# A change to a kernel

A Trainium2 kernel in raw Bass. Each change is traced through the code before it is run; then its result is given, and at the end why.

## The inputs

From the reference program:

~~~python
kernel_name = 'mk_xattn_seq_d2_seqx_r8_8b004c'
~~~

The reference program's inputs, by name, type and shape:

~~~text
x: float32 [4, 256, 160]
ctx_2048: float32 [4, 1601, 256]
fside_Bx4x4_0: float32 [4, 4, 4]
fside_S_0: float32 [256]
L0_xattn_w_q: float32 [160, 160]
L0_xattn_w_k: float32 [256, 160]
L0_xattn_w_v: float32 [256, 160]
L0_xattn_w_k_ip: float32 [256, 160]
L0_xattn_w_v_ip: float32 [256, 160]
L0_xattn_w_out: float32 [160, 160]
L0_xattn_b_out: float32 [160]
L1_xattn_W_q: float32 [160, 160]
L1_xattn_W_k: float32 [256, 160]
L1_xattn_W_v: float32 [256, 160]
L1_xattn_W_k_ip: float32 [256, 160]
L1_xattn_W_v_ip: float32 [256, 160]
L1_xattn_W_out: float32 [160, 160]
L1_xattn_b_out: float32 [160]
~~~

## The kernel

This version passes the check below. Parts that the changes do not touch are left out, as marked.

~~~python
from contextlib import ExitStack
import numpy as np
import concourse.bass as bass
from concourse import mybir
F32 = mybir.dt.float32
BF16 = mybir.dt.bfloat16
F16 = mybir.dt.float16
U32 = mybir.dt.uint32
ALU = mybir.AluOpType
ACT = mybir.ActivationFunctionType
AX = mybir.AxisListType
P = 128
B, S, D, C = 4, 256, 160, 256
H, DH = 20, 8
TOK = 1601
IP = (8, 4)
TXT = (TOK - IP[0], TOK - IP[1])
NT = (TOK + P - 1) // P
NPAD = NT * P
NK = 1600
PAIRS = H // 2
G = B * PAIRS
NH = S // P
U = B * NH
VW = 13
KROWS = 96
Q_PART = (0, 0, 0, 1, 1, 2)
K_RUNS = ((0, 3), (3, 2), (5, 1))
SCALE = float(DH) ** -0.5
EPS = 1e-12
NEG = -10000.0
SEM_SCALE = 0.5
SHIFT = (0.0, 14 * float(np.log(2.0)) / SCALE)
KSEG = ((0, 0, 128, 0, 0), (1, 0, 32, 0, 16), (1, 32, 96, 1, 0), (2, 0, 64, 1, 12))
def build(nc, x, ctx_in, bbox, spatial, w, consts, out):
    top = ExitStack()
    with top:
        def sbuf(name, shape, dt, stack=top):
            return stack.enter_context(nc.sbuf_tensor(name, shape, dt))
        KS = [nc.dram_tensor(f"k_parts_{l}", [B * H, 3, DH, NK], BF16).ap() for l in range(2)]
        QS = [nc.dram_tensor(f"q_parts_{l}", [B * H, 6, DH, S], BF16).ap() for l in range(2)]
        VS = [nc.dram_tensor(f"v_cols_{l}", [G, P, NT * 2 * VW], F32).ap() for l in range(2)]
        ps_x = top.enter_context(nc.psum_tensor("ps_x", [P, 2, 512], F32))
        ps_y = top.enter_context(nc.psum_tensor("ps_y", [P, 2, 512], F32))
        ps_t = top.enter_context(nc.psum_tensor("ps_t", [P, 2, 512], F32))
        ps_v = top.enter_context(nc.psum_tensor("ps_v", [P, 512], F32))
        ps_n = top.enter_context(nc.psum_tensor("ps_n", [P, 512], F32))
        banks = [ps_x[:, 0], ps_x[:, 1], ps_y[:, 0], ps_y[:, 1], ps_t[:, 0], ps_t[:, 1], ps_v[:, :], ps_n[:, :]]
        K = dict(
            ident=sbuf("ident", [P, P], F32), identb=sbuf("identb", [P, P], BF16), fold=sbuf("fold", [P, 2 * VW], F32),
            xq=sbuf("xq", [P, U, D], F32),
            qT0=sbuf("qT0", [P, U * P], F32), qT1=sbuf("qT1", [D - P, U * P], F32),
            ipT=sbuf("ipT", [P, 2, B, IP[0]], F32),
            eh=sbuf("eh", [P, B, NT, C], F16), el=sbuf("el", [P, B, NT, C], F16),
            einv=sbuf("einv", [P, B], F32),
            res=sbuf("res", [P, G, NH, 2 * VW], F32),
            n2=sbuf("n2", [P, G, 4], F32),
        )
        prepare(nc, K, banks, ctx_in, x, w, consts, KS, VS)
        queries(nc, K, 0, banks, w["wq"][0], QS[0])
        attend(nc, K, 0, KS[0], QS[0], VS[0], ps_x, ps_y, ps_t, ps_v, ps_n)
        close(nc, K, 0, banks, w, consts, bbox, spatial, None)
        queries(nc, K, 1, banks, w["wq"][1], QS[1])
        attend(nc, K, 1, KS[1], QS[1], VS[1], ps_x, ps_y, ps_t, ps_v, ps_n)
        close(nc, K, 1, banks, w, consts, bbox, spatial, out)
SLOT = (0, 2, 4, 5, 6, 7, 8, 9)
ITEM_AT = ({1: (4,), 3: (5,), 4: (6,), 6: (7,), 8: (8,), 9: (9,)}, {1: (4,), 3: (5,), 4: (6,), 5: (7,), 7: (8,), 8: (9,)})
def prepare(nc, K, banks, ctx_in, x, w, consts, KS, VS):
    with ExitStack() as st:
        def sbuf(name, shape, dt):
            return st.enter_context(nc.sbuf_tensor(name, shape, dt))
        def sem(name):
            return st.enter_context(nc.semaphore(name))
        LAST = TOK - P * (NT - 1)
        TR, KI, KC = (NT + 1) // 2, 12, 400
        e32 = sbuf("e32", [P, NT, C], F32)
        ctxT = sbuf("ctxT", [P, 2, NPAD], F32)
        kp = sbuf("kp", [P, 3, 3, NK], BF16)
        rem = sbuf("rem", [P, 2, KC], F32)
# ... lines 80 to 85 left out
        pool_init = sem("pool_init")
# ... lines 87 to 91 left out
        amax_done, amax_all, bits = sem("amax_done"), sem("amax_all"), sem("bits")
        eh_done, el_done = sem("eh_done"), sem("el_done")
        def fills(b, n):
            return 4 * b + n // 8 + 1
        with nc.Block() as block:
            @block.sync
            def _(sp):
                sp.dma_start(K["ident"][:], consts["ident"]).then_inc(const_in, 16)
                sp.dma_start(K["fold"][:], consts["fold"]).then_inc(const_in, 16)
                sp.wait_ge(init, 1)
                def load(b):
                    src = ctx_in[b] if isinstance(b, int) else ctx_in[bass.ds(b, 1)].rearrange("a t c -> (a t) c")
                    sp.dma_start(e32[:, 0:NT - 1, :], src[0:P * (NT - 1)].rearrange("(t p) c -> p t c", p=P)).then_inc(ctx_loaded, 16)
                    sp.dma_start(e32[0:LAST, NT - 1, :], src[P * (NT - 1):TOK]).then_inc(ctx_loaded, 16)
                def send(b):
                    for m, r0, rows, l, h0 in KSEG:
                        sp.wait_ge(k2_done, KI * b + 4 * (m + 1))
                        sp.wait_ge(init, 1)
                        for part in range(3):
                            dst = KS[l][bass.ds(b * H + h0, rows // DH), part]
                            sp.dma_start(dst, kp[r0:r0 + rows, m, part, :]).then_inc(k_sent, 16)
                    sp.wait_ge(freed[7], fills(b, 31))
                    sp.wait_ge(init, 1)
                    for l in range(2):
                        dst = VS[l][bass.ds(b * PAIRS, PAIRS)].rearrange("g p n -> p g n")
                        sp.dma_start(dst, vaug[:, l * PAIRS:(l + 1) * PAIRS].rearrange("p g t i n -> p g (t i n)")).then_inc(v_sent, 16)
                load(0)
                for l in range(2):
                    sp.dma_start(wk[:, :, l * D:(l + 1) * D], w["wk"][l].rearrange("(c p) n -> p c n", p=P)).then_inc(weights_in, 16)
                    sp.dma_start(wv[:, :, l * D:(l + 1) * D], w["wv"][l].rearrange("(c p) n -> p c n", p=P)).then_inc(weights_in, 16)
                sp.dma_start(K["xq"][:], x.rearrange("b (h p) c -> p (b h) c", p=P)).then_inc(const_in, 16)
                def turn(b):
                    sp.wait_ge(el_done, 2 * b)
                    sp.wait_ge(freed[TR - 1], fills(b - 1, TR - 1))
                    sp.wait_ge(init, 1)
                    load(b)
                    send(b - 1)
                turn(1)
                with sp.Fori(2, B, 1) as b:
                    turn(b)
                send(B - 1)
                sp.wait_ge(const_in, 48)
                sp.wait_ge(k_sent, 16 * 3 * len(KSEG) * B)
                sp.wait_ge(v_sent, 16 * 2 * B)
            @block.tensor
            def _(pe):
                pe.wait_ge(const_in, 48)
                pe.wait_ge(weights_in, 64)
                def batch(b, first):
                    def bank(n):
                        if n >= 8 or not first:
                            pe.wait_ge(freed[n % 8], fills(b, n) - 1)
                        return banks[n % 8]
                    pe.wait_ge(ctx_loaded, 32 * (b + 1))
                    for n in range(TR):
                        ps = bank(n)
                        for t in range(2 * n, min(2 * n + 2, NT)):
                            for c in range(2):
                                at = ((t % 2) * 2 + c) * P
                                last = pe.transpose(ps[:, at:at + P], e32[:, t, c * P:(c + 1) * P], K["ident"][:])
                        last.then_inc(filled[n % 8], 1)
                    for n in range(TR):
                        pe.wait_ge(freed[n], fills(b, n))
                    for n in range(KI):
                        m, kc = n // 4, n % 4
                        rows = min(P, 2 * D - m * P)
                        ps = bank(TR + n)
                        for c in range(2):
                            last = pe.matmul(ps[0:rows, 0:KC], wk[:, c, m * P:m * P + rows],
                                             ctxT[:, c, kc * KC:(kc + 1) * KC], start=(c == 0), stop=(c == 1))
                        last.then_inc(filled[(TR + n) % 8], 1)
                    pe.wait_ge(ip_done, 2 * (b + 1))
                    for t in range(NT):
                        n = TR + KI + t
                        ps = bank(n)
                        for c in range(2):
                            last = pe.matmul(ps[:, 0:2 * D + IP[1]], ctxT[:, c, t * P:(t + 1) * P], wv[:, c, :],
                                             start=(c == 0), stop=(c == 1))
                        last.then_inc(filled[n % 8], 1)
                batch(0, True)
                with pe.Fori(1, B, 1) as b:
                    batch(b, False)
            def copy_transposed(eng, copy, b, n):
                nt = 2 if n < TR - 1 else 1
                eng.wait_ge(filled[n], fills(b, n))
                src = banks[n][:, 0:nt * 2 * P].rearrange("p (t c q) -> p c t q", t=nt, c=2)
                dst = ctxT[:, :, 2 * n * P:(2 * n + nt) * P].rearrange("p c (t q) -> p c t q", t=nt)
                copy(dst, src).then_inc(freed[n], 1)
            @block.scalar
            def _(act):
                def batch(b, first):
                    for n in (1, 3, 5):
                        copy_transposed(act, nc.scalar.copy, b, n)
                    if not first:
                        act.wait_ge(k_sent, 16 * 3 * len(KSEG) * b)
                    for n in range(KI):
                        m, kc = n // 4, n % 4
                        rows = min(P, 2 * D - m * P)
                        act.wait_ge(filled[(TR + n) % 8], fills(b, TR + n))
                        nc.scalar.copy(kp[0:rows, m, 0, kc * KC:(kc + 1) * KC], banks[(TR + n) % 8][0:rows, 0:KC]).then_inc(k0_done, 1)
                        if n == 3:
                            act.wait_ge(bits, 4 * (b + 1))
                            scale = ebits[:, 2:3].bitcast(F32)
                            act.wait_ge(init, 3)
                            for t0, t1, rows in ((0, NT - 1, P), (NT - 1, NT, TXT[1] - P * (NT - 1))):
                                dst = K["eh"][0:rows, b, t0:t1, :] if isinstance(b, int) else K["eh"][0:rows, bass.ds(b, 1), t0:t1, :].rearrange("p b t c -> p (b t) c")
                                nc.scalar.activation(dst, e32[0:rows, t0:t1, :], ACT.Copy, scale=scale[0:rows]).then_inc(eh_done, 1)
                    act.wait_ge(pool_init, 4)
                    if not first:
                        act.wait_ge(v_sent, 16 * 2 * b)
                    for t in range(NT):
                        n = TR + KI + t
                        act.wait_ge(filled[n % 8], fills(b, n))
                        for l in range(2):
                            rows = min(P, TXT[l] - t * P)
                            nc.scalar.copy(vaug[0:rows, l * PAIRS:(l + 1) * PAIRS, t, :, 0:DH],
                                           banks[n % 8][0:rows, l * D:(l + 1) * D].rearrange("p (g i d) -> p g i d", g=PAIRS, i=2))
                        rows = min(P, TXT[1] - t * P)
                        dots = banks[n % 8][0:rows, 2 * D:2 * D + IP[1]].unsqueeze(1).unsqueeze(1)
                        nc.scalar.copy(vaug[0:rows, PAIRS:2 * PAIRS, t, :, DH + 1:VW],
                                       dots.to_broadcast([rows, PAIRS, 2, IP[1]])).then_inc(freed[n % 8], 1)
                batch(0, True)
                with act.Fori(1, B, 1) as b:
                    batch(b, False)
            @block.gpsimd
            def _(pool):
                nc.gpsimd.memset(vaug[:], 0.0).then_inc(pool_init, 1)
                pool.wait_ge(pool_init, 1)
                for l in range(2):
                    rows = TXT[l] - P * (NT - 1)
                    ones = vaug[:, l * PAIRS:(l + 1) * PAIRS, :, :, DH]
                    nc.gpsimd.memset(ones[:, :, 0:NT - 1], 1.0)
                    last = nc.gpsimd.memset(ones[0:rows, :, NT - 1], 1.0)
                last.then_inc(pool_init, 3)
                def batch(b):
                    pool.wait_ge(amax_done, b + 1)
                    nc.gpsimd.partition_all_reduce(amax[:, 1:2], amax[:, 0:1], P, bass.bass_isa.ReduceOp.max).then_inc(amax_all, 1)
                for b in range(B):
                    batch(b)
            @block.vector
            def _(dve):
                nc.vector.memset(e32[64:P, NT - 1, :], 0.0).then_inc(init, 1)
                nc.vector.memset(K["eh"][:, :, NT - 1, :], 0.0).then_inc(init, 1)
                nc.vector.memset(K["el"][:, :, NT - 1, :], 0.0).then_inc(init, 1)
                dve.wait_ge(init, 3)
                dve.wait_ge(const_in, 48)
                nc.vector.tensor_copy(K["identb"][:], K["ident"][:]).then_inc(init, 1)
                dve.wait_ge(init, 4)
                def batch(b, first):
                    for n in (0, 2, 4, 6):
                        copy_transposed(dve, nc.vector.tensor_copy, b, n)
# ... lines 243 to 249 left out
                    for n in range(KI):
# ... lines 251 to 262 left out
                        if n == 1:
                            dve.wait_ge(amax_all, b + 1)
                            if not first:
                                dve.wait_ge(el_done, 2 * b)
                            e = ebits[:, 0:1]
                            nc.vector.tensor_scalar(e, amax[:, 1:2].bitcast(U32), 23, None, ALU.logical_shift_right).then_inc(bits, 1)
                            dve.wait_ge(bits, 4 * b + 1)
                            nc.vector.tensor_scalar(e, e, 15, None, ALU.max).then_inc(bits, 1)
                            dve.wait_ge(bits, 4 * b + 2)
                            nc.vector.tensor_scalar(ebits[:, 1:2], e, -1, 268, ALU.mult, ALU.add)
                            nc.vector.tensor_scalar(ebits[:, 3:4], e, -14, None, ALU.add).then_inc(bits, 1)
                            dve.wait_ge(bits, 4 * b + 3)
                            einv = K["einv"][:, b:b + 1] if isinstance(b, int) else K["einv"][:, bass.ds(b, 1)]
                            nc.vector.tensor_scalar(einv.bitcast(U32), ebits[:, 3:4], 23, None, ALU.logical_shift_left)
                            nc.vector.tensor_scalar(ebits[:, 2:3], ebits[:, 1:2], 23, None, ALU.logical_shift_left).then_inc(bits, 1)
                            dve.wait_ge(bits, 4 * b + 4)
                        if n in (5, 6):
# ... lines 280 to 287 left out
def queries(nc, K, layer, banks, wq, QS):
    with ExitStack() as st:
        def sbuf(name, shape, dt):
            return st.enter_context(nc.sbuf_tensor(f"{name}_{layer}", shape, dt))
        def sem(name):
            return st.enter_context(nc.semaphore(f"{name}_{layer}"))
# ... lines 294 to 301 left out
        with nc.Block() as block:
            @block.sync
            def _(sp):
                sp.dma_start(w0[:], wq[0:P]).then_inc(w_in, 16)
                sp.dma_start(w1[:], wq[P:D]).then_inc(w_in, 16)
                for m in range(2):
                    sp.wait_ge(cut[m], 4)
                with sp.Fori(0, B, 1) as b:
                    for m in range(2):
                        h0, nh = ((0, P // DH), (P // DH, R1 // DH))[m]
                        for j, part in enumerate(Q_PART):
                            dst = QS[bass.ds(b * H + h0, nh), j]
                            sp.dma_start(dst, parts[m][:, part, bass.ds(b * S, S)]).then_inc(sent, 16)
                sp.wait_ge(sent, 16 * 12 * B)
            @block.tensor
            def _(pe):
                for u in range(U):
                    pe.transpose(banks[u // 4][:, (u % 4) * P:(u % 4 + 1) * P], K["xq"][:, u, 0:P], K["ident"][:])
                    last = pe.transpose(banks[2 + u // 4][0:R1, (u % 4) * P:(u % 4 + 1) * P], K["xq"][:, u, P:D], K["ident"][:])
                last.then_inc(turned, 1)
                pe.wait_ge(w_in, 32)
                pe.wait_ge(xT_done, 4)
                for n in range(2):
                    for m, (c0, c1) in enumerate(((0, P), (P, D))):
                        ps = banks[4 + 2 * m + n][0:c1 - c0, :]
                        pe.matmul(ps, w0[:, c0:c1], xT0[:, n * 512:(n + 1) * 512], start=True, stop=False)
                        pe.matmul(ps, w1[:, c0:c1], xT1[:, n * 512:(n + 1) * 512], start=False, stop=True).then_inc(made, 1)
            @block.scalar
            def _(act):
                act.wait_ge(turned, 1)
                for n in range(2):
                    nc.scalar.copy(xT0[:, n * 512:(n + 1) * 512], banks[n]).then_inc(xT_done, 1)
                act.wait_ge(made, 4)
                for n in range(2):
                    nc.scalar.copy(K["qT0"][:, n * 512:(n + 1) * 512], banks[4 + n]).then_inc(q_done, 1)
                for n in range(2):
                    nc.scalar.copy(K["qT1"][:, n * 512:(n + 1) * 512], banks[6 + n][0:R1, :]).then_inc(q_done, 1)
            def cut_parts(eng, m, q):
                steps = cut[m]
# ... lines 341 to 348 left out
            def _(dve):
                dve.wait_ge(turned, 1)
                for n in range(2):
                    nc.vector.tensor_copy(xT1[:, n * 512:(n + 1) * 512], banks[2 + n][0:R1, :]).then_inc(xT_done, 1)
                dve.wait_ge(q_done, 2)
                cut_parts(nc.vector, 0, K["qT0"][:])
                dve.wait_ge(q_done, 4)
                cut_parts(nc.vector, 1, K["qT1"][:])
def attend(nc, K, layer, KS, QS, VS, ps_x, ps_y, ps_t, ps_v, ps_n):
    with ExitStack() as st:
        def sbuf(name, shape, dt):
            return st.enter_context(nc.sbuf_tensor(f"{name}_{layer}", shape, dt))
        def sem(name):
            return st.enter_context(nc.semaphore(f"{name}_{layer}"))
        NV = TXT[layer]
        RING = 4
        CUT = ((NV + 1) // 2, NV // 2)
        kb = sbuf("kb", [P, RING, NPAD], BF16)
        qb = sbuf("qb", [P, RING, 2 * S], BF16)
        vb = sbuf("vb", [P, 2, NT, 2, VW], F32)
        pe32 = sbuf("pe32", [P, 2, NT, 2 * S], F32)
        if layer:
            ph = sbuf("ph", [P, 2, NT, 2 * S], F16)
            pl = sbuf("pl", [P, 2, NT, 2 * S], F16)
            junk = sbuf("junk", [P, 2, S], F32)
        acc = sbuf("acc", [P, 2, S], F32)
        mx = sbuf("mx", [P, 2, 8], F32)
        mm = sbuf("mm", [P, 2, 4], F32)
        mn = sbuf("mn", [P, 2, 4], F32)
        shift = sbuf("shift", [P, 4], F32)
        mp = sbuf("mp", [P, 2, 4, 2], BF16)
        ready = sem("ready")
        kq_loaded = [sem(f"kq_loaded_{n}") for n in range(RING)]
        v_loaded = [sem(f"v_loaded_{n}") for n in range(2)]
        chunk_made, chunk_max = sem("chunk_made"), sem("chunk_max")
        m1, m2, m3, m_parts = sem("m1"), sem("m2"), sem("m3"), sem("m_parts")
        m_turned, m_rows = sem("m_turned"), sem("m_rows")
        st_made, exp_done = sem("st_made"), sem("exp_done")
        acc_made, acc_out, turned, turned_out = sem("acc_made"), sem("acc_out"), sem("turned"), sem("turned_out")
        if layer:
            half_done, low_done, norm_made, norm_out = sem("half_done"), sem("low_done"), sem("norm_made"), sem("norm_out")
        HALVES = (NT + 1) // 2
        def at_least(eng, semaphore, value):
            if not isinstance(value, int) or value > 0:
                eng.wait_ge(semaphore, value)
        def uses(k, o, n):
            return (4 // n) * k + o // n + 1
        def steps(eng, step):
            for s in range(-1, 2):
                step(0, s)
            with eng.Fori(0, (G - 4) // 4, 1) as k:
                for o in range(2, 6):
                    step(k, o)
            for s in range(G - 2, G + 2):
                step(0, s)
        def has(k, o, d):
            return not isinstance(k, int) or 0 <= o + d < G
        with nc.Block() as block:
            @block.sync
            def _(sp):
                sp.wait_ge(ready, 3)
                def load(k, o):
                    s, n = 4 * k + o, o % RING
                    if not isinstance(s, int) or s >= RING:
                        sp.wait_ge(st_made, NT * (s - RING + 1))
                        sp.wait_ge(ready, 3)
                    for i in range(2):
                        for j, parts in K_RUNS:
                            src = KS[bass.ds(2 * s + i, 1), 0:parts, :, 0:NV].rearrange("h j d k -> (h j d) k")
                            r0 = 48 * i + DH * j
                            sp.dma_start(kb[r0:r0 + DH * parts, n, 0:NV], src).then_inc(kq_loaded[n], 16)
                        src = QS[bass.ds(2 * s + i, 1)].rearrange("h j d q -> (h j d) q")
                        sp.dma_start(qb[48 * i:48 * i + 48, n, i * S:(i + 1) * S], src).then_inc(kq_loaded[n], 16)
                def load_v(k, o):
                    s = 4 * k + o
                    if not isinstance(s, int) or s >= 2:
                        sp.wait_ge(acc_made, s - 1)
                        sp.wait_ge(ready, 3)
                    src = VS[bass.ds(s, 1)].rearrange("g p n -> (g p) n")
                    sp.dma_start(vb[:, o % 2].rearrange("p t i n -> p (t i n)"), src).then_inc(v_loaded[o % 2], 16)
                for s in range(RING):
                    load(0, s)
                    if s:
                        load_v(0, s - 1)
                with sp.Fori(1, G // 4, 1) as k:
                    for o in range(4):
                        load(k, o)
                        load_v(k, o - 1)
                load_v(0, G - 1)
            @block.tensor
            def _(pe):
                pe.wait_ge(ready, 4)
                def scores(k, o, c):
                    if not has(k, o, 1):
                        return
                    n = (o + 1) % RING
                    hh, e = c // 2, c % 2
                    if c == 0:
                        pe.wait_ge(kq_loaded[n], 128 * uses(k, o + 1, RING))
                    ps = (ps_x, ps_y)[SLOT[c] % 2]
                    k0, k1 = (0, CUT[0]) if e == 0 else (CUT[0], NV)
                    for a in range(k0, k1, 512):
                        z = min(a + 512, k1)
                        last = pe.matmul(ps[:, (a - k0) // 512, 0:z - a], qb[0:KROWS, n, hh * P:(hh + 1) * P],
                                         kb[0:KROWS, n, a:z], start=True, stop=True)
                    last.then_inc(chunk_made, 1)
                def turn_max(k, o):
                    if not has(k, o, 0):
                        return
                    s = 4 * k + o
                    pe.wait_ge(m_parts, s + 1)
                    for hh in range(4):
                        last = pe.matmul(ps_y[KROWS:KROWS + 2, 0, hh * P:(hh + 1) * P], mp[:, o % 2, hh, :], K["identb"][:],
                                         start=True, stop=True)
                    last.then_inc(m_turned, 1)
                def turn_result(k, o):
                    if not has(k, o, -2):
                        return
                    s = 4 * k + o
                    pe.wait_ge(acc_out, s - 1)
                    for h in range(NH):
                        last = pe.matmul(ps_y[:, 0, 32 * h:32 * h + 2 * VW], acc[:, o % 2, h * P:(h + 1) * P], K["fold"][:],
                                         start=True, stop=True)
                    last.then_inc(turned, 1)
                def item(k, o, n):
                    s = 4 * k + o
                    if n == 0 and has(k, o, 1):
                        at_least(pe, chunk_max, 8 * s + 7)
                    if n == 1 and has(k, o, 0):
                        at_least(pe, chunk_max, 8 * s + 8)
                    if n == 2 and has(k, o, 1):
                        at_least(pe, chunk_max, 8 * (s + 1) + 1)
                    if n == 3 and has(k, o, -2):
                        at_least(pe, m_rows, s + 1) if has(k, o, 0) else at_least(pe, turned_out, s - 2)
                    if n in (4, 6, 7, 8, 9) and has(k, o, 1):
                        at_least(pe, chunk_max, 8 * (s + 1) + (2 if n == 4 else n - 3))
                    if n == 5 and has(k, o, 1):
                        at_least(pe, m_rows, s + 1) if has(k, o, 0) else None
                        at_least(pe, turned_out, s - 1) if has(k, o, -2) else None
                    if n == 1:
                        turn_max(k, o)
                    elif n == 3:
                        turn_result(k, o)
                    else:
                        scores(k, o, SLOT.index(n))
                def exponents(k, o, t):
                    if not has(k, o, 0):
                        return
                    s, n = 4 * k + o, o % RING
                    if t == 0:
                        pe.wait_ge(m_rows, s + 1)
                    at_least(pe, exp_done, NT * s + t - 1)
                    pe.matmul(ps_t[:, (o + t) % 2, :], kb[0:KROWS + 2, n, t * P:(t + 1) * P], qb[0:KROWS + 2, n, :],
                              start=True, stop=True).then_inc(st_made, 1)
                def products(k, o, tiles):
                    if not has(k, o, -1):
                        return
                    s, n = 4 * k + o, (o - 1) % 2
                    if tiles[0] == 0:
                        at_least(pe, acc_out, s - 1)
                        pe.wait_ge(v_loaded[n], 16 * uses(k, o - 1, 2))
                    pe.wait_ge(exp_done, NT * (s - 1) + tiles[-1] + 1)
                    for i in range(2):
                        for t in tiles:
                            r0 = 32 * (2 * i + t % 2)
                            last = pe.matmul(ps_v[r0:r0 + VW, 0:S], vb[:, n, t, i, :], pe32[:, n, t, i * S:(i + 1) * S],
                                             start=(t < 2), stop=(t >= NT - 2))
                    if tiles[-1] == NT - 1:
                        last.then_inc(acc_made, 1)
                def norm_unit(k, o, q):
                    s, n = 4 * k + o, (o - 1) % 2
                    hh, t = q // NT, q % NT
                    if t == 0:
                        at_least(pe, norm_out, 4 * (s - 1) + hh)
                    if hh == 0:
                        pe.wait_ge(low_done, HALVES * (s - 1) + t // 2 + 1)
                    b = batch_of
                    hi, lo = ph[:, n, t, hh * P:(hh + 1) * P], pl[:, n, t, hh * P:(hh + 1) * P]
                    eh, el = b("eh", t), b("el", t)
                    pe.matmul(ps_n[:, 0:C], hi, eh, start=(t == 0), stop=False)
                    pe.matmul(ps_n[:, 0:C], hi, el, start=False, stop=False)
                    last = pe.matmul(ps_n[:, 0:C], lo, eh, start=False, stop=(t == NT - 1))
                    if t == NT - 1:
                        last.then_inc(norm_made, 1)
                batch_of = None
                def step(k, o):
                    nonlocal batch_of
                    s = 4 * k + o
                    if layer and has(k, o, -1):
                        if isinstance(s, int):
                            bb = (s - 1) // PAIRS
                            batch_of = lambda name, t: K[name][:, bb, t, :]
                        else:
                            bb = pe.snap((s - 1) // PAIRS)
                            batch_of = lambda name, t: K[name][:, bass.ds(bb, 1), t, :].rearrange("p b c -> p (b c)")
                    for n in range(4):
                        item(k, o, n)
                    for t in range(NT):
                        units = range(4 * t, 4 * t + 4) if layer and has(k, o, -1) else ()
                        before = [q for q in units if q // NT != (4 * t + 3) // NT]
                        for q in before:
                            norm_unit(k, o, q)
                        exponents(k, o, t)
                        for n in ITEM_AT[layer].get(t, ()):
                            item(k, o, n)
                        if t % 2 == 1:
                            products(k, o, (t - 1, t))
                        elif t == NT - 1:
                            products(k, o, (t,))
                        for q in units:
                            if q not in before:
                                norm_unit(k, o, q)
                steps(pe, step)
            @block.scalar
            def _(act):
                def step(k, o):
                    s = 4 * k + o
                    n = o % RING
                    def square(d, hh):
                        if not layer or not has(k, o, d):
                            return
                        act.wait_ge(norm_made, 4 * (s + d) + hh + 1)
                        g = 4 * (s + d) + hh
                        dst = K["n2"][:].rearrange("p g h -> p (g h)")
                        dst = dst[:, g:g + 1] if isinstance(g, int) else dst[:, bass.ds(g, 1)]
                        if not isinstance(g, int) or g >= 2:
                            act.wait_ge(norm_out, g - 1)
                        nc.scalar.activation(junk[:, hh % 2, :], ps_n[:, 0:C], ACT.Square, accum_out=dst).then_inc(norm_out, 1)
                    square(-2, 3)
                    if has(k, o, 0):
                        act.wait_ge(m_turned, s + 1)
                        nc.scalar.copy(qb[KROWS:KROWS + 2, n, :], ps_y[KROWS:KROWS + 2, 0, :]).then_inc(m_rows, 1)
                    for t in range(NT):
                        if t in (3, 6, 9):
                            square(-1, t // 3 - 1)
                        if has(k, o, 0):
                            if t == 0 and (not isinstance(s, int) or s >= 2):
                                act.wait_ge(acc_made, s - 1)
                                if layer:
                                    act.wait_ge(low_done, HALVES * (s - 1))
                                    act.wait_ge(norm_made, 4 * (s - 1))
                            act.wait_ge(st_made, NT * s + t + 1)
                            nc.scalar.activation(pe32[:, o % 2, t, :], ps_t[:, (o + t) % 2, :], ACT.Exp, scale=SCALE).then_inc(exp_done, 1)
                            if layer and (t % 2 == 1 or t == NT - 1):
                                t0 = t - t % 2
                                act.wait_ge(exp_done, NT * s + t + 1)
                                nc.scalar.copy(ph[:, o % 2, t0:t + 1, :], pe32[:, o % 2, t0:t + 1, :]).then_inc(half_done, 1)
                        if t == 2 and has(k, o, -2):
                            act.wait_ge(turned, s - 1)
                            dst = K["res"][:, s - 2] if isinstance(s, int) else K["res"][:, bass.ds(s - 2, 1)].rearrange("p g h n -> p (g h) n")
                            src = ps_y[:, 0, 0:32 * NH].rearrange("p (h n) -> p h n", h=NH)[:, :, 0:2 * VW]
                            nc.scalar.copy(dst, src).then_inc(turned_out, 1)
                steps(act, step)
            @block.gpsimd
            def _(pool):
                nc.gpsimd.memset(shift[:], SHIFT[layer])
                nc.gpsimd.memset(kb[:], 0.0).then_inc(ready, 1)
                nc.gpsimd.memset(qb[:], 0.0).then_inc(ready, 1)
                pool.wait_ge(ready, 3)
                nc.gpsimd.memset(kb[KROWS:KROWS + 2, :, 0:NV], 1.0).then_inc(ready, 1)
                def step(k, o):
                    if not has(k, o, 1):
                        return
                    s, n = 4 * k + o + 1, (o + 1) % 2
                    pool.wait_ge(m1, s + 1)
                    nc.gpsimd.tensor_tensor(mn[:, n], mm[:, n], shift[:], ALU.add).then_inc(m2, 1)
                    if not isinstance(s, int) or s >= 2:
                        pool.wait_ge(m_turned, s - 1)
                    nc.gpsimd.tensor_tensor(mp[:, n, :, 0], mm[:, n], shift[:], ALU.add).then_inc(m3, 1)
                    pool.wait_ge(m2, s + 1)
                    pool.wait_ge(m3, s + 1)
                    nc.gpsimd.tensor_tensor(mp[:, n, :, 1], mn[:, n], mp[:, n, :, 0], ALU.subtract).then_inc(m_parts, 1)
                steps(pool, step)
            @block.vector
            def _(dve):
                nc.vector.memset(ps_v[:], 0.0).then_inc(ready, 1)
                def step(k, o):
                    s = 4 * k + o
                    def chunk(c):
                        if not has(k, o, 1):
                            return
                        if c == 0 and (not isinstance(s, int) or s >= 1):
                            dve.wait_ge(m1, s)
                        dve.wait_ge(chunk_made, 8 * (s + 1) + c + 1)
                        w = CUT[c % 2]
                        src = (ps_x, ps_y)[SLOT[c] % 2][:].rearrange("p a b -> p (a b)")[:, 0:w]
                        nc.vector.tensor_reduce(mx[:, (o + 1) % 2, c:c + 1], src, AX.X, ALU.max).then_inc(chunk_max, 1)
                    def low(n):
                        if not layer or not has(k, o, 0):
                            return
                        t0, t1 = 2 * n, min(2 * n + 2, NT)
                        dve.wait_ge(half_done, HALVES * s + n + 1)
                        nc.vector.tensor_tensor(pl[:, o % 2, t0:t1, :], pe32[:, o % 2, t0:t1, :], ph[:, o % 2, t0:t1, :],
                                                ALU.subtract).then_inc(low_done, 1)
                    chunk(0)
                    if has(k, o, -2):
                        dve.wait_ge(acc_made, s - 1)
                        nc.vector.tensor_copy(acc[:, o % 2, :], ps_v[:, 0:S]).then_inc(acc_out, 1)
                    for c in range(1, 8):
                        chunk(c)
                        if c == 7 and has(k, o, 1):
                            dve.wait_ge(chunk_max, 8 * (s + 2))
                            if not isinstance(s, int) or s >= 1:
                                dve.wait_ge(m3, s)
                            nc.vector.tensor_reduce(mm[:, (o + 1) % 2], mx[:, (o + 1) % 2].rearrange("p (h e) -> p h e", e=2),
                                                    AX.X, ALU.max, negate=True).then_inc(m1, 1)
                        low(c - 1)
                steps(dve, step)
def close(nc, K, layer, banks, w, consts, bbox, spatial, out):
    with ExitStack() as st:
        def sbuf(name, shape, dt):
            return st.enter_context(nc.sbuf_tensor(f"{name}_{layer}", shape, dt))
        def sem(name):
            return st.enter_context(nc.semaphore(f"{name}_{layer}"))
        n = IP[layer]
        W = H * n
        CH = ((0, P), (P, D))
        RC = ((0, min(P, W)),) + (((P, W),) if W > P else ())
# ... lines 667 to 686 left out
        NLOAD = 7 + len(RC) + (NH + 1 if layer else 2)
# ... lines 688 to 690 left out
        centred, exp_done, prob_done = sem("centred"), sem("exp_done"), sem("prob_done")
# ... lines 692 to 710 left out
        with nc.Block() as block:
            @block.sync
            def _(sp):
                def load(dst, src):
                    sp.dma_start(dst, src).then_inc(loaded, 16)
                load(wki[:], w["wk_ip"][layer].rearrange("(c p) n -> p c n", p=P))
                load(wvi[:], w["wv_ip"][layer].rearrange("(c p) n -> p c n", p=P))
                load(wo[0][:], w["wo"][layer][0:P])
                load(wo[1][:], w["wo"][layer][P:D])
                load(bias[:], w["bo"][layer].partition_broadcast(P))
                load(mask_k[0][:], consts[f"mask_k{layer}"][0:P])
                load(mask_k[1][:], consts[f"mask_k{layer}"][P:D])
                for i, (a, b) in enumerate(RC):
                    load(mask_v[i][:], consts[f"mask_v{layer}"][a:b])
                if layer:
                    for h in range(NH):
                        load(spat[:, h:h + 1], spatial[h * P:(h + 1) * P].rearrange("(p o) -> p o", o=1))
                    load(ones[:], consts["ones"])
                else:
                    load(boxes[:].rearrange("p b m c -> p (b m c)"), bbox.rearrange("b m c -> (b m c)").partition_broadcast(P))
                    load(grid[:], consts["grid"])
                if out is not None:
                    for u in range(U):
                        sp.wait_ge(y_out, u + 1)
                        b, h = u // NH, u % NH
                        sp.dma_start(out[b, h * P:(h + 1) * P, :], K["xq"][:, u, :]).then_inc(stored, 16)
                    sp.wait_ge(stored, 16 * U)
# ... lines 738 to 790 left out
            @block.scalar
            def _(act):
                act.wait_ge(kip_made, 1)
                for i, (a, b) in enumerate(CH):
                    nc.scalar.copy(kip[i][:].rearrange("p b n -> p (b n)"), banks[i][0:b - a, 0:B * n]).then_inc(kip_out, 1)
                if layer:
                    nc.scalar.activation(root[:], K["n2"][:], ACT.Sqrt).then_inc(root_done, 1)
                    act.wait_ge(sq_made, 1)
                    nc.scalar.activation(ipn[:].rearrange("p b n -> p (b n)"), banks[6][:, 0:B * n], ACT.Sqrt).then_inc(root_done, 1)
                act.wait_ge(centred, 1)
                nc.scalar.activation(sc[:], sc[:], ACT.Exp).then_inc(exp_done, 1)
                for u in range(U):
                    act.wait_ge(pT_made, u + 1)
                    nc.scalar.copy(pT[0][:, u, :], banks[u][0:RC[0][1], 0:P]).then_inc(pT_out0, 1)
                    if len(RC) > 1:
                        nc.scalar.copy(pT[1][:, u, :], banks[u][0:RC[1][1] - P, P:2 * P]).then_inc(pT_out1, 1)
                for u in range(U):
                    act.wait_ge(oT_made, u + 1)
                    nc.scalar.copy(oT[0][:, u, :], banks[u][:, 0:P]).then_inc(oT_out0, 1)
                    nc.scalar.copy(oT[1][:, u, :], banks[u][0:D - P, P:2 * P]).then_inc(oT_out1, 1)
            @block.gpsimd
            def _(pool):
                pool.wait_ge(loaded, 16 * NLOAD)
                nc.gpsimd.tensor_tensor(base[:], K["xq"][:], bias[:].unsqueeze(1).to_broadcast([P, U, D]), ALU.add).then_inc(base_done, 1)
            @block.vector
            def _(dve):
# ... lines 817 to 893 left out
                link(last)
                dve.wait_ge(exp_done, 1)
                link(vec.tensor_reduce(ssum[:], flat, AX.X, ALU.add))
                link(vec.reciprocal(ssum[:], ssum[:]))
# ... lines 898 to 908 left out
def kernel(**inputs):
# ... lines 910 to 914 left out
    def give(name, a):
        a = np.ascontiguousarray(a)
        arrays[f"in_{name}"] = a
        aps[name] = nc.dram_tensor(f"in_{name}", a.shape, mybir.dt.from_np(a.dtype), kind="ExternalInput").ap()
    for name, a in inputs.items():
        give(name, a)
    fold = np.zeros((P, 2 * VW), f)
# ... lines 922 to 937 left out
    out = nc.dram_tensor("out_0", (B, S, D), F32, kind="ExternalOutput").ap()
# ... lines 939 to 950 left out
~~~

## The check

Each version is built for the chip and then run in the instruction-level simulator with its race detector on. The run must end, and the outputs must be finite and agree with the reference within bounds. A version can fail by a data race, a semaphore race, a deadlock, NaN or inf, wrong values, a read of memory that it has not written, or a refusal by the build. The simulator fills memory that was never written with NaN and refuses most reads of bytes that still belong to an earlier tile.

## Change 1, to the kernel above

~~~diff
--- before.py
+++ after.py
@@ -23,6 +23,7 @@
 NH = S // P
 U = B * NH
 VW = 13
+RING = 4
 KROWS = 96
 Q_PART = (0, 0, 0, 1, 1, 2)
 K_RUNS = ((0, 3), (3, 2), (5, 1))
@@ -55,6 +56,8 @@
             einv=sbuf("einv", [P, B], F32),
             res=sbuf("res", [P, G, NH, 2 * VW], F32),
             n2=sbuf("n2", [P, G, 4], F32),
+            kb=sbuf("kb", [P, RING, NPAD], BF16),
+            qb=sbuf("qb", [P, RING, 2 * S], BF16),
         )
         prepare(nc, K, banks, ctx_in, x, w, consts, KS, VS)
         queries(nc, K, 0, banks, w["wq"][0], QS[0])
@@ -63,8 +66,8 @@
         queries(nc, K, 1, banks, w["wq"][1], QS[1])
         attend(nc, K, 1, KS[1], QS[1], VS[1], ps_x, ps_y, ps_t, ps_v, ps_n)
         close(nc, K, 1, banks, w, consts, bbox, spatial, out)
-SLOT = (0, 2, 4, 5, 6, 7, 8, 9)
-ITEM_AT = ({1: (4,), 3: (5,), 4: (6,), 6: (7,), 8: (8,), 9: (9,)}, {1: (4,), 3: (5,), 4: (6,), 5: (7,), 7: (8,), 8: (9,)})
+CHUNK_AT = ({0: (0,), 1: (1,), 2: (2,), 4: (3,), 5: (4,), 7: (5,), 8: (6,), 9: (7,)},
+            {0: (0,), 1: (1,), 2: (2,), 4: (3,), 5: (4,), 7: (5,), 8: (6,), 9: (7,)})
 def prepare(nc, K, banks, ctx_in, x, w, consts, KS, VS):
     with ExitStack() as st:
         def sbuf(name, shape, dt):
@@ -226,7 +229,14 @@
                 def batch(b):
                     pool.wait_ge(amax_done, b + 1)
                     nc.gpsimd.partition_all_reduce(amax[:, 1:2], amax[:, 0:1], P, bass.bass_isa.ReduceOp.max).then_inc(amax_all, 1)
-                for b in range(B):
+                batch(0)
+                pool.wait_ge(amax_all, 1)
+                nc.gpsimd.memset(K["qb"][:], 0.0)
+                nc.gpsimd.memset(K["kb"][:, :, TXT[0]:NPAD], 0.0).then_inc(pool_init, 1)
+                pool.wait_ge(pool_init, 5)
+                nc.gpsimd.memset(K["kb"][KROWS:KROWS + 2, :, 0:TXT[0]], 1.0).then_inc(pool_init, 1)
+                pool.wait_ge(pool_init, 6)
+                for b in range(1, B):
                     batch(b)
             @block.vector
             def _(dve):
@@ -361,10 +371,8 @@
         def sem(name):
             return st.enter_context(nc.semaphore(f"{name}_{layer}"))
         NV = TXT[layer]
-        RING = 4
         CUT = ((NV + 1) // 2, NV // 2)
-        kb = sbuf("kb", [P, RING, NPAD], BF16)
-        qb = sbuf("qb", [P, RING, 2 * S], BF16)
+        kb, qb = K["kb"], K["qb"]
         vb = sbuf("vb", [P, 2, NT, 2, VW], F32)
         pe32 = sbuf("pe32", [P, 2, NT, 2 * S], F32)
         if layer:
@@ -388,6 +396,10 @@
         if layer:
             half_done, low_done, norm_made, norm_out = sem("half_done"), sem("low_done"), sem("norm_made"), sem("norm_out")
         HALVES = (NT + 1) // 2
+        def TILE_POS(t):
+            return t + 1 if t < 3 else t + 2
+        def TURN(o, pos):
+            return (o + pos) % 2
         def at_least(eng, semaphore, value):
             if not isinstance(value, int) or value > 0:
                 eng.wait_ge(semaphore, value)
@@ -406,12 +418,12 @@
         with nc.Block() as block:
             @block.sync
             def _(sp):
-                sp.wait_ge(ready, 3)
+                sp.wait_ge(ready, 2)
                 def load(k, o):
                     s, n = 4 * k + o, o % RING
                     if not isinstance(s, int) or s >= RING:
                         sp.wait_ge(st_made, NT * (s - RING + 1))
-                        sp.wait_ge(ready, 3)
+                        sp.wait_ge(ready, 2)
                     for i in range(2):
                         for j, parts in K_RUNS:
                             src = KS[bass.ds(2 * s + i, 1), 0:parts, :, 0:NV].rearrange("h j d k -> (h j d) k")
@@ -423,7 +435,7 @@
                     s = 4 * k + o
                     if not isinstance(s, int) or s >= 2:
                         sp.wait_ge(acc_made, s - 1)
-                        sp.wait_ge(ready, 3)
+                        sp.wait_ge(ready, 2)
                     src = VS[bass.ds(s, 1)].rearrange("g p n -> (g p) n")
                     sp.dma_start(vb[:, o % 2].rearrange("p t i n -> p (t i n)"), src).then_inc(v_loaded[o % 2], 16)
                 for s in range(RING):
@@ -437,15 +449,16 @@
                 load_v(0, G - 1)
             @block.tensor
             def _(pe):
-                pe.wait_ge(ready, 4)
+                pe.wait_ge(ready, 2)
                 def scores(k, o, c):
                     if not has(k, o, 1):
                         return
-                    n = (o + 1) % RING
+                    s, n = 4 * k + o + 1, (o + 1) % RING
                     hh, e = c // 2, c % 2
                     if c == 0:
                         pe.wait_ge(kq_loaded[n], 128 * uses(k, o + 1, RING))
-                    ps = (ps_x, ps_y)[SLOT[c] % 2]
+                    at_least(pe, chunk_max, 8 * s + c - 1)
+                    ps = (ps_x, ps_y)[c % 2]
                     k0, k1 = (0, CUT[0]) if e == 0 else (CUT[0], NV)
                     for a in range(k0, k1, 512):
                         z = min(a + 512, k1)
@@ -457,8 +470,9 @@
                         return
                     s = 4 * k + o
                     pe.wait_ge(m_parts, s + 1)
+                    at_least(pe, exp_done, NT * s - 1)
                     for hh in range(4):
-                        last = pe.matmul(ps_y[KROWS:KROWS + 2, 0, hh * P:(hh + 1) * P], mp[:, o % 2, hh, :], K["identb"][:],
+                        last = pe.matmul(ps_t[KROWS:KROWS + 2, TURN(o, 0), hh * P:(hh + 1) * P], mp[:, o % 2, hh, :], K["identb"][:],
                                          start=True, stop=True)
                     last.then_inc(m_turned, 1)
                 def turn_result(k, o):
@@ -466,39 +480,22 @@
                         return
                     s = 4 * k + o
                     pe.wait_ge(acc_out, s - 1)
+                    at_least(pe, exp_done, NT * s + 2 if has(k, o, 0) else NT * G)
                     for h in range(NH):
-                        last = pe.matmul(ps_y[:, 0, 32 * h:32 * h + 2 * VW], acc[:, o % 2, h * P:(h + 1) * P], K["fold"][:],
+                        last = pe.matmul(ps_t[:, TURN(o, 4), 32 * h:32 * h + 2 * VW], acc[:, o % 2, h * P:(h + 1) * P], K["fold"][:],
                                          start=True, stop=True)
                     last.then_inc(turned, 1)
-                def item(k, o, n):
-                    s = 4 * k + o
-                    if n == 0 and has(k, o, 1):
-                        at_least(pe, chunk_max, 8 * s + 7)
-                    if n == 1 and has(k, o, 0):
-                        at_least(pe, chunk_max, 8 * s + 8)
-                    if n == 2 and has(k, o, 1):
-                        at_least(pe, chunk_max, 8 * (s + 1) + 1)
-                    if n == 3 and has(k, o, -2):
-                        at_least(pe, m_rows, s + 1) if has(k, o, 0) else at_least(pe, turned_out, s - 2)
-                    if n in (4, 6, 7, 8, 9) and has(k, o, 1):
-                        at_least(pe, chunk_max, 8 * (s + 1) + (2 if n == 4 else n - 3))
-                    if n == 5 and has(k, o, 1):
-                        at_least(pe, m_rows, s + 1) if has(k, o, 0) else None
-                        at_least(pe, turned_out, s - 1) if has(k, o, -2) else None
-                    if n == 1:
-                        turn_max(k, o)
-                    elif n == 3:
-                        turn_result(k, o)
-                    else:
-                        scores(k, o, SLOT.index(n))
                 def exponents(k, o, t):
                     if not has(k, o, 0):
                         return
                     s, n = 4 * k + o, o % RING
                     if t == 0:
                         pe.wait_ge(m_rows, s + 1)
-                    at_least(pe, exp_done, NT * s + t - 1)
-                    pe.matmul(ps_t[:, (o + t) % 2, :], kb[0:KROWS + 2, n, t * P:(t + 1) * P], qb[0:KROWS + 2, n, :],
+                    if t == 4 and has(k, o, -2):
+                        pe.wait_ge(turned_out, s - 1)
+                    elif t != 1:
+                        at_least(pe, exp_done, NT * s + t - (0 if t in (0, 3) else 1))
+                    pe.matmul(ps_t[:, TURN(o, TILE_POS(t)), :], kb[0:KROWS + 2, n, t * P:(t + 1) * P], qb[0:KROWS + 2, n, :],
                               start=True, stop=True).then_inc(st_made, 1)
                 def products(k, o, tiles):
                     if not has(k, o, -1):
@@ -541,16 +538,17 @@
                         else:
                             bb = pe.snap((s - 1) // PAIRS)
                             batch_of = lambda name, t: K[name][:, bass.ds(bb, 1), t, :].rearrange("p b c -> p (b c)")
-                    for n in range(4):
-                        item(k, o, n)
+                    turn_max(k, o)
                     for t in range(NT):
                         units = range(4 * t, 4 * t + 4) if layer and has(k, o, -1) else ()
                         before = [q for q in units if q // NT != (4 * t + 3) // NT]
                         for q in before:
                             norm_unit(k, o, q)
                         exponents(k, o, t)
-                        for n in ITEM_AT[layer].get(t, ()):
-                            item(k, o, n)
+                        if t == 2:
+                            turn_result(k, o)
+                        for c in CHUNK_AT[layer].get(t, ()):
+                            scores(k, o, c)
                         if t % 2 == 1:
                             products(k, o, (t - 1, t))
                         elif t == NT - 1:
@@ -577,7 +575,10 @@
                     square(-2, 3)
                     if has(k, o, 0):
                         act.wait_ge(m_turned, s + 1)
-                        nc.scalar.copy(qb[KROWS:KROWS + 2, n, :], ps_y[KROWS:KROWS + 2, 0, :]).then_inc(m_rows, 1)
+                        nc.scalar.copy(qb[KROWS:KROWS + 2, n, :], ps_t[KROWS:KROWS + 2, TURN(o, 0), :]).then_inc(m_rows, 1)
+                    if has(k, o, -2):
+                        act.wait_ge(acc_made, s - 1)
+                        nc.scalar.copy(acc[:, o % 2, :], ps_v[:, 0:S]).then_inc(acc_out, 1)
                     for t in range(NT):
                         if t in (3, 6, 9):
                             square(-1, t // 3 - 1)
@@ -588,7 +589,7 @@
                                     act.wait_ge(low_done, HALVES * (s - 1))
                                     act.wait_ge(norm_made, 4 * (s - 1))
                             act.wait_ge(st_made, NT * s + t + 1)
-                            nc.scalar.activation(pe32[:, o % 2, t, :], ps_t[:, (o + t) % 2, :], ACT.Exp, scale=SCALE).then_inc(exp_done, 1)
+                            nc.scalar.activation(pe32[:, o % 2, t, :], ps_t[:, TURN(o, TILE_POS(t)), :], ACT.Exp, scale=SCALE).then_inc(exp_done, 1)
                             if layer and (t % 2 == 1 or t == NT - 1):
                                 t0 = t - t % 2
                                 act.wait_ge(exp_done, NT * s + t + 1)
@@ -596,16 +597,13 @@
                         if t == 2 and has(k, o, -2):
                             act.wait_ge(turned, s - 1)
                             dst = K["res"][:, s - 2] if isinstance(s, int) else K["res"][:, bass.ds(s - 2, 1)].rearrange("p g h n -> p (g h) n")
-                            src = ps_y[:, 0, 0:32 * NH].rearrange("p (h n) -> p h n", h=NH)[:, :, 0:2 * VW]
+                            src = ps_t[:, TURN(o, 4), 0:32 * NH].rearrange("p (h n) -> p h n", h=NH)[:, :, 0:2 * VW]
                             nc.scalar.copy(dst, src).then_inc(turned_out, 1)
                 steps(act, step)
             @block.gpsimd
             def _(pool):
-                nc.gpsimd.memset(shift[:], SHIFT[layer])
-                nc.gpsimd.memset(kb[:], 0.0).then_inc(ready, 1)
-                nc.gpsimd.memset(qb[:], 0.0).then_inc(ready, 1)
-                pool.wait_ge(ready, 3)
-                nc.gpsimd.memset(kb[KROWS:KROWS + 2, :, 0:NV], 1.0).then_inc(ready, 1)
+                nc.gpsimd.memset(shift[:], SHIFT[layer]).then_inc(ready, 1)
+                pool.wait_ge(ready, 2)
                 def step(k, o):
                     if not has(k, o, 1):
                         return
@@ -621,6 +619,8 @@
                 steps(pool, step)
             @block.vector
             def _(dve):
+                if layer:
+                    nc.vector.memset(kb[KROWS:KROWS + 2, :, TXT[0]:NV], 1.0)
                 nc.vector.memset(ps_v[:], 0.0).then_inc(ready, 1)
                 def step(k, o):
                     s = 4 * k + o
@@ -631,7 +631,7 @@
                             dve.wait_ge(m1, s)
                         dve.wait_ge(chunk_made, 8 * (s + 1) + c + 1)
                         w = CUT[c % 2]
-                        src = (ps_x, ps_y)[SLOT[c] % 2][:].rearrange("p a b -> p (a b)")[:, 0:w]
+                        src = (ps_x, ps_y)[c % 2][:].rearrange("p a b -> p (a b)")[:, 0:w]
                         nc.vector.tensor_reduce(mx[:, (o + 1) % 2, c:c + 1], src, AX.X, ALU.max).then_inc(chunk_max, 1)
                     def low(n):
                         if not layer or not has(k, o, 0):
@@ -641,9 +641,6 @@
                         nc.vector.tensor_tensor(pl[:, o % 2, t0:t1, :], pe32[:, o % 2, t0:t1, :], ph[:, o % 2, t0:t1, :],
                                                 ALU.subtract).then_inc(low_done, 1)
                     chunk(0)
-                    if has(k, o, -2):
-                        dve.wait_ge(acc_made, s - 1)
-                        nc.vector.tensor_copy(acc[:, o % 2, :], ps_v[:, 0:S]).then_inc(acc_out, 1)
                     for c in range(1, 8):
                         chunk(c)
                         if c == 7 and has(k, o, 1):
~~~

### Trace

1. The diff in order.
- `RING = 4` becomes a module constant.
- `kb` and `qb` move into `K`.
- `SLOT`/`ITEM_AT` become `CHUNK_AT`.
- `prepare` gains three Pool memsets on `qb` and `kb`, with `pool_init` reaching 6.
- `attend` takes `K["kb"]` and `K["qb"]`, and adds `TILE_POS` and `TURN`.
- The `ready` threshold becomes 2.
- `scores` alternates `ps_x`/`ps_y` by `c % 2`, with a wait inside.
- `turn_max` and `turn_result` move from `ps_y` to `ps_t`; `item` and its waits go.
- `exponents` gets new waits and banks.
- The `acc` copy moves from VectorE to ScalarE.
- The Pool memsets of `kb`/`qb` leave `attend`; VectorE sets ones in `kb[96:98, :, 1593:1597]` in layer 1.

2. Space. The added residents are 4*1664*2 = 13312 and 4*512*2 = 4096 bytes.
- `K` was 512+256+104+5120+4096+4096+256+26624+26624+16+8320+640 = 76664, now 94072.
- Layer 1 `attend` adds 2704+53248+26624+26624+2048+2048+176 = 113472. That gives 207544 against about 208 KiB, the same total as before the move.
- `prepare` shows e32 13312, ctxT 13312, kp 28800, rem 3200. From use, vaug is 27040 and the weights about 5.2 KB, so roughly 185 KB plus small tiles. The declarations are partly left out, so the total is not exact, but about 28 KB remains.

3. `kb`/`qb` contents. Are all bytes written before use?
- `qb` is zeroed whole. The loads write only rows 48i..48i+47 in column half i, so the off-diagonal blocks stay zero through both layers.
- `kb[:, :, 1593:1664]` is zero and rows 96:98, columns 0:1593 are one.
- The runs 3+2+1 parts of 8 rows fill 48 rows per head over 0:NV.
- Layer 1 has NV = 1597: the DMAs cover 1593:1597 for rows 0:96 and VectorE sets ones there for rows 96:98. Columns 1597:1664 stay zero.
- `exponents` reads rows 0:98, columns up to 1664. Rows 96:98 of `qb` come from the `m_rows` copy before tile 0. Nothing is missing.

4. Pool in `prepare`. The `qb` memset has no increment, and the next memset on the same queue increments `pool_init` to 5. The ones memset then raises it to 6. ScalarE waits for 4, reached only after `last.then_inc(pool_init, 3)`; later values come from the same engine and do not disturb it. `wait_ge(amax_all, 1)` follows `batch(0)`, whose input does not depend on these memsets. No cycle arises, and batches 1..3 still run. Each `attend` touches the buffers in a later Block.

5. `ready`. One increment is from the `shift` memset, one from the `ps_v` memset, so 2 needs both. The layer 1 `kb` memset precedes the `ps_v` memset on VectorE, whose queue the Trainium skill (ScalarE/VectorE/GpSimdE queues) calls strict FIFO and whose next op starts only after the pipe empties; hence PE at `ready` 2 sees the ones. SP writes only rows 0:96 meanwhile.

6. `ps_t` rotation. Positions are turn_max 0, tiles 0..2 at 1..3, turn_result 4, tiles 3..12 at 5..14: 15 positions, odd. The next step's position 0 has bank (o+1)%2, opposite to position 14 at o%2. For each bank's last user, at step s:
- turn_max: previous is position 13, tile 11 of s-1, needing NT*(s-1)+12 = NT*s-1. Present.
- tile 0: tile 12 of s-1, needing NT*s. Present.
- tile 1: turn_max, read by the `m_rows` copy; waited at t == 0.
- tile 2: tile 0, NT*s+1. Present.
- turn_result: tile 1, NT*s+2. Present.
- tile 3: tile 2, NT*s+3. Present.
- tile 4: turn_result, `turned_out` s-1; without one, exp_done NT*s+3.
- tile 5: tile 3, NT*s+4; tile 12: tile 10, NT*s+11. Present.
In the dynamic loop s = 4k+o keeps o's parity.

7. Ends. At s = 0, values -1 and 0 are skipped. At s = 40, turn_result uses bank 0 after exp_done 520, all tiles. At s = 41 it uses bank 1, whose last result (s = 39) was awaited by tile 4 of step 39. ScalarE reads `TURN(o, 4)` after `turned` s-1. These match.

8. `scores`. Chunk index 8s+c has predecessor 8s+c-2 in its pair, so chunk_max 8s+c-1 is exact: group 0, c=2 needs 1; group 5, c=0 needs 39. The VectorE reduce uses the same `c % 2`. The removed `m_rows` and `turned_out` waits guarded `ps_y`, which now holds only scores.

9. `acc` on ScalarE. At step s it waits `acc_made` s-1, raised by the products of step s-1. Does that protect `acc[:, o % 2]` from turn_result(s-2)? PE ran that earlier, and matmuls complete in order. `turn_result` and the next `products` both wait `acc_out` s-1. The unwritten rows of `ps_v` hold the memset zeros, ordered through `ready`, PE and `acc_made`.

10. The wait removed from VectorE: `acc_made` s-1. Does `low` lose its guard on `pl[:, o % 2]`? The last norm units of group s-2 (q 48..51) run after the products of t = 12, so that wait never covered them. `half_done` does: ScalarE waited norm_made 4*(s-1) before the exponentials and the `ph` copy. `mx` reuse still waits m1, and `mm` still waits m3.

11. Deadlock in layer 1.
- PE's chunk 7 at t = 9 needs chunk 5 reduced. VectorE runs low(3) first, which needs tiles 6 and 7, issued already. Chunk 6 at t = 8 needs low(2), tile 5; chunk 4 at t = 5 needs low(0).
- Chunk 2 at t = 2 needs chunk 0 of s+1, behind low(6) of step s-1, whose tile 12 is issued.
- Norm unit 13 waits for square 0, which ScalarE does at t = 3 after tile 2 and `turned_out`; turn_result was issued at t = 2. Units 26 and 39 wait for squares before exponentials 6 and 9, and exponents(6) and (9) need only exp_done +5 and +8.
- ScalarE's early wait on `acc_made` s-1 depends only on step s-1 work. turn_max needs m_parts s+1, from chunk 7 of step s-1. No loop closes.

12. Operands. The new turn_max output is `ps_t[96:98, bank, 512 columns]`, four disjoint pieces each starting a group, within one bank. ScalarE reads PSUM and writes SBUF, and Pool touches only SBUF. All are legal.

13. Weighing. No fault found. The riskiest new access is the result turn in `ps_t` between tiles 1 and 4, closed by `exp_done` NT*s+2 before it and `pe.wait_ge(turned_out, s - 1)` at tile 4. The left-out declarations in `prepare` leave a small doubt over space. The forecast is a pass.

Verdict before the run: it passes the check (chance of passing: 88 in 100).

### Result

The version passed the check.

## Why change 1 passed

A near version failed with a semaphore race:

~~~text
SemaphoreRace: Pool (I-2844) waits for semaphore $140 ready_0 >= 1, which can be met by Pool (I-2842) (incremented it to 1) and also by DVE (I-2921) (incremented it to 2): on hardware the wait may pass after either.
~~~

From that version to this one:

~~~diff
--- before.py
+++ after.py
@@ -603,8 +603,6 @@
             @block.gpsimd
             def _(pool):
-                if layer:
-                    nc.gpsimd.memset(kb[KROWS:KROWS + 2, :, TXT[0]:NV], 1.0)
                 nc.gpsimd.memset(shift[:], SHIFT[layer]).then_inc(ready, 1)
-                pool.wait_ge(ready, 1)
+                pool.wait_ge(ready, 2)
                 def step(k, o):
                     if not has(k, o, 1):
@@ -622,4 +620,6 @@
             @block.vector
             def _(dve):
+                if layer:
+                    nc.vector.memset(kb[KROWS:KROWS + 2, :, TXT[0]:NV], 1.0)
                 nc.vector.memset(ps_v[:], 0.0).then_inc(ready, 1)
                 def step(k, o):
~~~

The easiest place to break was the reduced `ready` semaphore. Two engines raise it: Pool by `nc.gpsimd.memset(shift[:], SHIFT[layer]).then_inc(ready, 1)` and VectorE by `nc.vector.memset(ps_v[:], 0.0).then_inc(ready, 1)`. Nothing orders the two increments. The near version had `pool.wait_ge(ready, 1)`. Its message says that this wait on `ready_0` can be met by Pool (I-2842) and also by DVE (I-2921). A value of 1 therefore did not prove that `shift` was written.

This version has `pool.wait_ge(ready, 2)`. The total is two, so the value is reached only when both have fired, in either order. SP and PE wait for 2 as well. The rule behind the message is that, where each increment adds one as here, an increment which a wait does not count must be ordered after the wait or after the increments that it counts. The kernel before the change kept it with `pool.wait_ge(ready, 3)`, the sum of its first three increments. The fourth, on the ones memset, came only after that wait. In layer 1 the VectorE memset of `kb` stands before the `ps_v` memset, so a value of 2 also follows it in that queue.

The rotation of `ps_t` also holds: each of its 15 positions waits for the last reader of its bank. Whether the near version gives wrong values on a chip was not run.

The trace in hindsight. The forecast was right. Step 5 decided it: "so 2 needs both" is what separates this version from the near one. It named PE and SP but did not quote Pool's own wait, where the near version failed.

Step 5 has one false reason: "whose next op starts only after the pipe empties". The Trainium skill (VectorE, the DRAIN) says that a next op that is not held starts earlier, and that the DRAIN is no data-visibility fence. The code shows no wait between the two memsets.

The numbers recount correctly: 207544 bytes, 15 positions, and the thresholds of steps 6 and 8. Step 2 took the weights from their use, since the declarations are left out. The pass settles that space doubt and the deadlock question of step 11 for the check.

To carry over. When a change lowers a threshold on a semaphore that several engines raise without order between them, list every increment and check for each wait that every increment it does not count is ordered after the wait or after the increments it counts, including the wait on an engine that is itself one of the incrementers.
